# A change to a kernel

A Trainium2 kernel in raw Bass. Each change is traced through the code before it is run; then its result is given, and at the end why.

## The inputs

The reference program's inputs, by name, type and shape:

~~~text
x: float32 [64, 32, 128]
ctx_2048: float32 [64, 257, 256]
L0_xattn_w_qkv: float32 [384, 128]
L0_xattn_w_proj: float32 [128, 128]
L0_xattn_b_proj: float32 [128]
L0_attn_time_maa_x: float32 [1, 1, 128]
L0_attn_time_maa_w: float32 [1, 1, 128]
L0_attn_time_maa_k: float32 [1, 1, 128]
L0_attn_time_maa_v: float32 [1, 1, 128]
L0_attn_time_maa_r: float32 [1, 1, 128]
L0_attn_time_maa_g: float32 [1, 1, 128]
L0_attn_time_maa_w1: float32 [128, 160]
L0_attn_time_maa_w2: float32 [5, 32, 128]
L0_attn_time_decay: float32 [1, 1, 128]
L0_attn_time_decay_w1: float32 [128, 64]
L0_attn_time_decay_w2: float32 [64, 128]
L0_attn_time_faaaa: float32 [16, 8]
L0_attn_W_r: float32 [128, 128]
L0_attn_W_k: float32 [128, 128]
L0_attn_W_v: float32 [128, 128]
L0_attn_W_g: float32 [128, 128]
L0_attn_W_o: float32 [128, 128]
L0_attn_ln_w: float32 [128]
L0_attn_ln_b: float32 [128]
L0_ffn_gate_w: float32 [128, 8]
L0_ffn_Wg: float32 [8, 128, 352]
L0_ffn_Wu: float32 [8, 128, 352]
L0_ffn_Wd: float32 [8, 352, 128]
L0_ffn_Sg: float32 [128, 176]
L0_ffn_Su: float32 [128, 176]
L0_ffn_Sd: float32 [176, 128]
~~~

## The kernel

This version passes the check below. Parts that the changes do not touch are left out, as marked.

~~~python
from contextlib import ExitStack
import concourse.bass as bass
from concourse import mybir
F32 = mybir.dt.float32
F32R = mybir.dt.float32r
ALU = mybir.AluOpType
ACT = mybir.ActivationFunctionType
AX = mybir.AxisListType
BF16 = mybir.dt.bfloat16
I32 = mybir.dt.int32
P = 128
C = 128
B = 64
N = 32
NT = B * N // P
BLK = 512
NB = B * N // BLK
TPB = BLK // P
SPB = BLK // N
# ... lines 20 to 28 left out
TM = 32
TD = 64
E = 8
# ... lines 32 to 47 left out
def perceiver_layer(nc, t, out):
# ... lines 49 to 51 left out
    with ExitStack() as whole:
        def sem(name):
            return whole.enter_context(nc.semaphore(name))
        def sb(name, shape, scope=whole):
            return scope.enter_context(nc.sbuf_tensor(name, shape, F32))
        psum = whole.enter_context(nc.psum_tensor("psum", [P, 8, BLK], F32))
        bank = [psum[:, i, :] for i in range(8)]
# ... lines 59 to 71 left out
        same_head = sb("same_head", [P, P])
# ... lines 73 to 76 left out
        mix_w2_last = sb("mix_w2_last", [TD + TM, C])[TD:TD + TM, :]
        decay_w1 = sb("decay_w1", [P, TD])
        decay_w2 = sb("decay_w2", [TD, C])
        w_time = sb("w_time", [P, 5, C])
# ... lines 81 to 102 left out
        def ln_vector(v, which, x_ready=None):
            at = NB * which
            def centre(n):
# ... lines 106 to 109 left out
                v.wait_ge(s_ln_sum, at + n + 1)
                nc.vector.tensor_scalar(ln_negmean[:, tiles], ln_sum[:, tiles], -1.0 / C, None, ALU.mult).then_inc(s_ln_negmean, 1)
                v.wait_ge(s_ln_negmean, at + n + 1)
# ... lines 113 to 115 left out
            def variance(n):
                tiles = slice(TPB * n, TPB * n + TPB)
                v.wait_ge(s_ln_sq, at + n + 1)
                nc.vector.tensor_reduce(ln_sqsum[:, tiles], x_sq[:, tiles, :], AX.X, ALU.add).then_inc(s_ln_sqsum, 1)
                v.wait_ge(s_ln_sqsum, at + n + 1)
                nc.vector.tensor_scalar(ln_var[:, tiles], ln_sqsum[:, tiles], 1.0 / C, LN_EPS,
                                        ALU.mult, ALU.add).then_inc(s_ln_var, 1)
            def normalise_rows(n):
                tiles = slice(TPB * n, TPB * n + TPB)
                v.wait_ge(s_ln_rstd, at + n + 1)
                nc.vector.tensor_tensor(x_cen[:, tiles, :], x_cen[:, tiles, :],
                                        ln_rstd[:, tiles].unsqueeze(2).broadcast_to([P, TPB, C]),
                                        ALU.mult).then_inc(s_ln_norm, 1)
            centre(0)
            for n in range(NB):
                if n + 1 < NB:
                    centre(n + 1)
                variance(n)
# ... lines 134 to 141 left out
        def ln_scalar_evacuate(act, which, banks, blocks):
            for n in blocks:
                act.wait_ge(s_ln_turned, NB * which + n + 1)
                nc.scalar.copy(ln_T[:, BLK * n:BLK * n + BLK], bank[banks[n % 2]][:]).then_inc(s_ln_T, 1)
# ... lines 146 to 159 left out
        with ExitStack() as scope:
# ... lines 161 to 182 left out
            pT = sb("pT", [P, 2, 2, BLK], scope)
            pT_own = sb("pT_own", [P, 2, BLK], scope)
# ... lines 185 to 234 left out
            def own_rows(n, q):
                r = q % 2
                return v_own_pairs[64 * r:64 * r + N, SPB // 2 * n + q // 2:SPB // 2 * (n + 1):2, :]
# ... lines 238 to 260 left out
            def _(sp):
# ... lines 262 to 289 left out
                sp.dma_start(decay_w1[:], t["L0_attn_time_decay_w1"]).then_inc(s_time_w_in, 16)
                sp.dma_start(decay_w2[:], t["L0_attn_time_decay_w2"]).then_inc(s_time_w_in, 16)
                for k, name in enumerate(["W_r", "W_k", "W_v", "W_g", "W_o"]):
                    sp.dma_start(w_time[:, k, :], t["L0_attn_" + name]).then_inc(s_time_w_in, 16)
                for k, name in enumerate(["time_maa_x", "time_maa_w", "time_maa_k", "time_maa_v", "time_maa_r",
# ... lines 295 to 300 left out
                def expert_weights(turn):
                    if turn == 1:
                        sp.dma_start(w_gate[:], t["L0_ffn_Wg"].rearrange("e h i -> h e i")).then_inc(s_ffn_w_in, 16)
                    elif turn == 2:
                        sp.dma_start(w_up[:], t["L0_ffn_Wu"].rearrange("e h i -> h e i")).then_inc(s_ffn_w_in, 16)
                    elif turn == 3:
                        for k, (start, size) in enumerate(expert_chunks(I)):
                            sp.dma_start(w_down[:].rearrange("p (e k c) -> p e k c", e=E, c=C)[0:size, :, k, :],
                                         t["L0_ffn_Wd"][:, start:start + size, :].rearrange("e i c -> i e c")).then_inc(s_ffn_w_in, 16)
                    else:
# ... lines 311 to 313 left out
                        for k, (start, size) in enumerate(expert_chunks(IS)):
# ... lines 315 to 330 left out
            def _(pool):
# ... lines 332 to 359 left out
                g.tensor_copy(same_head[:].rearrange("p (h d) -> p h d", h=H),
# ... lines 361 to 363 left out
                def ready_q(b, par):
                    n = b // SPB if isinstance(b, int) else None
# ... lines 366 to 370 left out
                    g.tensor_tensor(q_heads[:, par], qT[:, queries_of(b)].unsqueeze(1).broadcast_to([P, HG, N]),
                                    head_in_group_scaled[:].unsqueeze(2).broadcast_to([P, HG, N]), ALU.mult)
                    g.tensor_copy(kT[:, par, NCTX - 1:KEYS], k_own[:, bass.ds(b, 1), :].rearrange("p a n -> p (a n)")).then_inc(s_ready_q, 1)
                def ready_v(b, u):
# ... lines 375 to 380 left out
                    g.tensor_tensor(v_now[:, u // 2], v_own[:, bass.ds(b * (C // 2), C)].unsqueeze(1).broadcast_to([P, 2, C]),
                                    own_row[:].unsqueeze(2).broadcast_to([P, 2, C]), ALU.mult).then_inc(s_ready_v, 2)
                def spread(b, par):
# ... lines 384 to 386 left out
                    g.tensor_tensor(inv_spread[:, par].rearrange("p (g h d) -> p g h d", g=G, h=HG),
                                    quad_of[:].unsqueeze(1).unsqueeze(3).broadcast_to([P, G, HG, D]),
                                    inv_sum[:, par].unsqueeze(2).unsqueeze(3).broadcast_to([P, G, HG, D]),
                                    ALU.mult).then_inc(s_spread, 1)
                def normalise(b, par):
                    pool.wait_ge(s_o_rows, b + 1)
                    g.tensor_tensor(o_masked[:], o_rows[:, par, 0:P].rearrange("p (h n) -> p h n", h=HG),
                                    head_in_group[:].unsqueeze(2).broadcast_to([P, HG, N]), ALU.mult).then_inc(s_o_steps, 1)
# ... lines 395 to 400 left out
                    g.tensor_tensor(attn_T[:, queries_of(b)], o_sum[:], o_rows[:, par, P:P + N], ALU.mult).then_inc(s_attn, 1)
# ... lines 402 to 422 left out
            def _(act):
                def projected(n):
                    act.wait_ge(s_proj, 3 * n + 1)
                    nc.scalar.copy(qT[:, BLK * n:BLK * n + BLK], bank[2][:]).then_inc(s_qT, 1)
                    act.wait_ge(s_proj, 3 * n + 2)
                    nc.scalar.copy(k_own[:, SPB * n:SPB * n + SPB, 0:N],
# ... lines 429 to 486 left out
            def _(pe):
# ... lines 488 to 493 left out
                def project(n):
                    cols = slice(BLK * n, BLK * n + BLK)
# ... lines 496 to 507 left out
                    for k in range(TPB):
                        last = pe.matmul(bank[4 + n % 2][:, C * k:C * k + C], ln_T[:, BLK * n + P * k:BLK * n + P * k + P],
# ... lines 510 to 513 left out
                for n in range(NB):
                    project(n)
                def keys(b, u):
# ... lines 517 to 534 left out
                def values(b, u, par):
# ... lines 536 to 543 left out
                    for c in range(KC):
                        for gr in range(G):
                            rows = slice(N * gr, N * gr + N)
                            pe.matmul(O_OUT[rows, :], v_in[:, u, c, rows],
                                      pT[:, par, gr // 2, P * (2 * (gr % 2) + c):P * (2 * (gr % 2) + c) + P],
                                      start=(c == 0), stop=False, skip_group_check=True)
                    for gr in range(G):
                        rows = slice(N * gr, N * gr + N)
                        pe.matmul(O_OUT[rows, :], v_now[0:OWN_ROWS, u // 2, par, rows],
# ... lines 553 to 556 left out
                keys(0, 0)
                keys(1, 1)
                pe.wait_ge(s_masks_dve, 2)
                def step(b, u):
                    par = u % 2
                    if exists(b):
# ... lines 563 to 569 left out
                        for gr in range(G):
                            rows = slice(N * gr, N * gr + N)
                            last = pe.matmul(bank[S_BANK[gr]][:, 0:KEYS],
                                             q_heads[rows, par].rearrange("p h n -> p (h n)"),
                                             kT[rows, par, :], start=True, stop=True)
                        last.then_inc(s_scores, 1)
                    if exists(b - 1):
# ... lines 577 to 581 left out
                        elif b == 1:
# ... lines 583 to 585 left out
                    if exists(b + 2):
                        keys(b + 2, (u + 2) % NSLOT)
# ... lines 588 to 597 left out
                for n in range(NB):
# ... lines 599 to 601 left out
                    for k in range(TPB):
                        last = pe.matmul(bank[n % 2][:, C * k:C * k + C], attn_T[:, BLK * n + P * k:BLK * n + P * k + P],
# ... lines 604 to 606 left out
            def _(v):
# ... lines 608 to 611 left out
                nc.vector.tensor_scalar(head_in_group_scaled[:], head_in_group[:], float(D) ** -0.5, None,
                                        ALU.mult).then_inc(s_masks_dve, 1)
# ... lines 614 to 616 left out
                nc.vector.tensor_scalar(same_head_mean[:], same_head[:], 1.0 / D, None, ALU.mult).then_inc(s_masks_dve, 1)
# ... lines 618 to 638 left out
                        if not first(b, 3):
                            v.wait_ge(s_pv, b - 2)
                        nc.vector.tensor_copy(pT[:, 1 - par, 1, :], bank[PT_BANK[1]]).then_inc(s_pT1_out, 1)
                        v.wait_ge(s_own_T, b)
                        nc.vector.tensor_copy(pT_own[0:OWN_ROWS, 1 - par, :], OWN_BANK[0:OWN_ROWS, :]).then_inc(s_own_out, 1)
                over_sequences(v, step)
                for n in range(NB):
                    v.wait_ge(s_proj_out, n + 1)
                    tiles = slice(TPB * n, TPB * n + TPB)
                    nc.vector.tensor_tensor(x_sq[:, tiles, :], bank[n % 2][:].rearrange("p (t c) -> p t c", c=C),
                                            b_rows[:].unsqueeze(1).broadcast_to([P, TPB, C]), ALU.add).then_inc(s_proj_bias, 1)
                    v.wait_ge(s_proj_bias, n + 1)
                    nc.vector.tensor_tensor(x_res[:, tiles, :], x_res[:, tiles, :], x_sq[:, tiles, :], ALU.add).then_inc(s_x1, 1)
        w_split = {(name, part): whole.enter_context(nc.sbuf_tensor(f"{name}_{part}", shape, F32R))
                   for name, shape in (("gate", [P, E, I]), ("up", [P, E, I]), ("shared_gate", [P, IS]), ("shared_up", [P, IS]))
                   for part in ("high", "low")}
        s_w_high = sem("s_w_high")
        s_w_low = sem("s_w_low")
        def weight_parts(name, e):
            routed, shared = {"gate": (w_gate, ws_gate), "up": (w_up, ws_up)}[name]
            if e < E:
                return routed[:, e, :], w_split[name, "high"][:, e, :], w_split[name, "low"][:, e, :]
            return shared[:], w_split["shared_" + name, "high"][:], w_split["shared_" + name, "low"][:]
        splits = [(name, e) for e in range(E + 1) for name in ("gate", "up")]
# ... lines 663 to 669 stand in the diff
            diff = tile("diff", [P, 2, BLK])
            mixed_x = tile("mixed_x", [P, BLK])
            mix_hidden = tile("mix_hidden", [P, BLK])
# ... lines 673 to 685 stand in the diff
            y_norm, y_affine, y_gated, decay_exp = [x_cen[:, TPB * k:TPB * k + TPB, :].rearrange("p t c -> p (t c)")
                                                    for k in range(4)]
            names = """s_params_turned s_params s_centre s_diff s_mixed_x s_hidden s_hidden_out
                s_mix s_mix_out s_mixed s_dhidden s_dexp s_decay
                s_recep s_key s_value s_gate s_decayed s_pair s_part s_y
                s_y_cen s_y_sq s_var s_y_log s_y_rstd s_y_norm s_y_affine s_y_gated s_out s_x2""".split()
            (s_params_turned, s_params, s_centre, s_diff, s_mixed_x, s_hidden, s_hidden_out,
# ... lines 693 to 739 stand in the diff
                g = nc.gpsimd
                ln_gpsimd(pool, 1)
                g.memset(gn_eps[:], GN_EPS)
                g.tensor_tensor(centre[:], ident[:], same_head_mean[:], ALU.subtract).then_inc(s_centre, 1)
# ... lines 744 to 775 stand in the diff
                        if n:
                            pool.wait_ge(s_out, n)
                        g.tensor_tensor(y_gated[:], y_affine[:], gate[:, par], ALU.mult).then_inc(s_y_gated, 1)
            @block.scalar
            def _(act):
                ln_scalar_square(act, 1, range(NB - 1))
                ln_scalar_evacuate(act, 1, (0, 1), [0])
                ln_scalar_square(act, 1, [NB - 1])
                ln_scalar_evacuate(act, 1, (0, 1), range(1, NB))
                act.wait_ge(s_params_turned, 1)
                nc.scalar.copy(params[:], bank[2][:, 0:NPAR]).then_inc(s_params, 1)
                for s in order:
                    n = s[1]
                    par = n % 2
                    if s[0] == "hidden":
                        act.wait_ge(s_hidden, n + 1)
                        if n:
                            act.wait_ge(s_mix, 5 * n)
# ... lines 794 to 801 stand in the diff
                        elif s[2] == "r":
                            if n >= 2:
                                act.wait_ge(s_pair, lag_no(n - 1, 0))
                            nc.scalar.copy(recep[:, par], source).then_inc(s_recep, 1)
                        elif s[2] == "k":
                            if n >= 2:
                                act.wait_ge(s_pair, lag_no(n - 1, 0))
                            nc.scalar.copy(key[:, par], source).then_inc(s_key, 1)
                        elif s[2] == "v":
                            if n >= 2:
                                act.wait_ge(s_part, lag_no(n - 1, 0))
                            nc.scalar.copy(value[:, par], source).then_inc(s_value, 1)
                        elif s[2] == "decay2":
                            nc.scalar.activation(decay_exp[:], source, ACT.Exp,
# ... lines 816 to 830 stand in the diff
                        if n:
                            act.wait_ge(s_y_norm, n)
                        nc.scalar.copy(y_cen[:], Y).then_inc(s_y_cen, 1)
                        if n:
                            act.wait_ge(s_var, n)
                        nc.scalar.activation(y_sq[:], Y, ACT.Square).then_inc(s_y_sq, 1)
                    elif s[0] == "variance":
                        act.wait_ge(s_var, n + 1)
                        act.wait_ge(s_centre, 1)
                        if n:
                            act.wait_ge(s_y_norm, n)
                        nc.scalar.activation(y_rstd[:], POST, ACT.Ln, bias=gn_eps[:]).then_inc(s_y_log, 1)
                        act.wait_ge(s_y_log, n + 1)
                        nc.scalar.activation(y_rstd[:], y_rstd[:], ACT.Exp, scale=-0.5).then_inc(s_y_rstd, 1)
                    elif s[0] == "norm":
                        act.wait_ge(s_y_norm, n + 1)
                        if n:
                            act.wait_ge(s_y_gated, n)
                        nc.scalar.activation(y_affine[:], y_norm[:], ACT.Identity, scale=params[:, PAR_LN_W:PAR_LN_W + 1],
                                             bias=params[:, PAR_LN_B:PAR_LN_B + 1]).then_inc(s_y_affine, 1)
            @block.tensor
            def _(pe):
# ... lines 853 to 871 stand in the diff
                    if s[0] == "hidden":
                        pe.wait_ge(s_mixed_x, n + 1)
                        if n == 0:
# ... lines 875 to 881 stand in the diff
                        f = s[2]
                        m = mix_no(n, f)
                        pe.wait_ge(s_hidden_out, n + 1)
                        if m >= 2:
                            pe.wait_ge(s_mix_out, m - 1)
                        rows = slice(TM * f, TM * f + TM)
# ... lines 888 to 910 stand in the diff
                            pe.wait_ge(s_centre, 1)
                            if n:
                                pe.wait_ge(s_y_sq, n)
                        pe.wait_ge(s_part, lag_no(n, lag) + 1)
                        pe.matmul(Y.rearrange(SEQ, n=N)[:, :, lag:N], centre[:],
                                  part[:, lag_no(n, lag) % RING, 0:SPB * (N - lag)].rearrange(SEQ, n=N - lag),
                                  start=(lag == 0), stop=(lag == N - 1)).then_inc(s_y, 1)
                    elif s[0] == "variance":
                        pe.wait_ge(s_y_sq, n + 1)
                        if n:
                            pe.wait_ge(s_x2, n)
                        pe.matmul(POST, same_head_mean[:], y_sq[:], start=True, stop=True).then_inc(s_var, 1)
                    elif s[0] == "output":
                        pe.wait_ge(s_y_log, n + 1)
                        pe.wait_ge(s_y_gated, n + 1)
                        for k in range(TPB):
                            last = pe.matmul(POST[:, C * k:C * k + C], y_gated[:, P * k:P * k + P], w_time[:, W_O, :],
                                             start=True, stop=True)
                        last.then_inc(s_out, 1)
            @block.vector
            def _(v):
                ln_vector(v, 1)
                v.wait_ge(s_params, 1)
                for s in order:
                    n = s[1]
                    par = n % 2
                    cols = slice(BLK * n, BLK * n + BLK)
                    if s[0] == "shift":
                        v.wait_ge(s_ln_T, NB + n + 1)
                        x = ln_T[:, cols].rearrange(SEQ, n=N)
                        dx = diff[:, par].rearrange(SEQ, n=N)
                        if n >= 2:
                            v.wait_ge(s_mix_out, 5 * (n - 1))
                        nc.vector.tensor_tensor(dx[:, :, 1:N], x[:, :, 0:N - 1], x[:, :, 1:N], ALU.subtract)
                        nc.vector.tensor_scalar(dx[:, :, 0:1], x[:, :, 0:1], -1.0, None, ALU.mult).then_inc(s_diff, 1)
                        v.wait_ge(s_diff, n + 1)
                        if n:
# ... lines 948 to 954 stand in the diff
                        v.wait_ge(s_mix, m + 1)
                        if m >= 2:
                            v.wait_ge(s_mixed, m - 1)
                        nc.vector.scalar_tensor_tensor(mix_part[:, m % 2, :], bank[MIX[m % 2]], params[:, k:k + 1],
                                                       diff[:, par], ALU.add, ALU.mult).then_inc(s_mix_out, 1)
                    elif s[0] == "pair":
                        lag = s[2]
                        if lag == 0:
# ... lines 963 to 990 stand in the diff
                        v.wait_ge(s_y_rstd, n + 1)
# ... lines 992 to 998 stand in the diff
                                                POST.rearrange("p (t c) -> p t c", c=C), ALU.add).then_inc(s_x2, 1)
        w_flat = {key: w[:].rearrange("p e i -> p (e i)") for key, w in w_split.items() if key[0] in ("gate", "up")}
        x_rows = nc.dram_tensor("x_rows", (TOKENS, C), F32, kind="Internal").ap()
        y_rows = nc.dram_tensor("y_rows", (P + TOP * TOKENS + NTILE * SLOTS, C), F32, kind="Internal").ap()
        x_rows_tiles = x_rows.rearrange("(t p) c -> p t c", p=P)
        y_rows_tiles = y_rows[P:P + TOP * TOKENS, :].rearrange("(m t p) c -> p m t c", p=P, m=TOP)
        with ExitStack() as scope:
            def tile(name, shape, dtype=F32):
                return scope.enter_context(nc.sbuf_tensor(name, shape, dtype))
            NTK = TOP * NT
            CHUNK = 8
            NCHUNK = NTK // CHUNK
            NXS = 11
            NYS = 12
            GROUP = 8
            PIECES = expert_chunks(IS)
            DOWN = expert_chunks(I)
            rank = tile("rank", [P, E])
            segment = tile("segment", [P, E, NT])
            ahead = tile("ahead", [P, P], BF16)
            all_ones = tile("all_ones", [P, P], BF16)
            row_no = tile("row_no", [P, P], BF16)
            tile_no = tile("tile_no", [P, NTILE], BF16)
            tile_no_e = tile("tile_no_e", [1, NTILE, E])
# ... lines 1023 to 1060 left out
            sh_silu = tile("sh_silu", [P, 2, BLK])
            sh_up = tile("sh_up", [P, 2, BLK])
            sh_hidden = tile("sh_hidden", [P, NB, len(PIECES), BLK])
# ... lines 1064 to 1068 left out
            y_in = [w[:].rearrange("p e i -> p (e i)")[:, BLK * TOP * k:BLK * TOP * (k + 1)]
                    .rearrange("p (m t c) -> p m t c", m=TOP, t=TPB) for w in (w_gate, w_up) for k in range(2)]
            rest = 2 * TOP * BLK
# ... lines 1072 to 1137 left out
            def _(pool):
# ... lines 1139 to 1143 left out
                def low_part(n):
                    cols = slice(BLK * n, BLK * n + BLK)
                    pool.wait_ge(s_ln_T, 2 * NB + n + 1)
                    pool.wait_ge(s_x_high, n + 1)
                    g.tensor_tensor(x_low[:, cols], ln_T[:, cols], x_high[:, cols].bitcast(F32), ALU.subtract).then_inc(s_x_low, 1)
                def shared_hidden(n):
                    for k, (start, size) in enumerate(PIECES):
# ... lines 1151 to 1153 left out
                        g.tensor_tensor(sh_hidden[0:size, n, k, :], sh_silu[0:size, q % 2, :], sh_up[0:size, q % 2, :],
                                        ALU.mult).then_inc(s_sh_hidden, 1)
                def token_part(c):
                    k = slice(CHUNK * c, CHUNK * c + CHUNK)
                    pool.wait_ge(s_tile_hot, c + 1)
                    g.tensor_tensor(tile_token[:, k, :], tile_hot[:, k, :],
                                    token_tile_no[:, k].unsqueeze(2).broadcast_to([P, CHUNK, NTILE]),
                                    ALU.mult).then_inc(s_tile_token, 1)
# ... lines 1162 to 1190 left out
                def gather(i):
                    slot = i % NXS
                    if i >= NXS:
                        pool.wait_ge(s_xs_turned, i - NXS + 1)
                    g.indirect_dma_start(xs[:, slot, :], None, x_rows,
                                         bass.IndirectOffsetOnAxis(ap=source_row[:, i:i + 1].bitcast(mybir.dt.uint32),
                                                                   axis=0)).then_inc(s_xs[slot], 16)
                def scatter(i):
                    slot = i % NYS
                    pool.wait_ge(s_ex_out, i + 1)
                    g.indirect_dma_start(y_rows, bass.IndirectOffsetOnAxis(ap=dest_row[:, i:i + 1].bitcast(mybir.dt.uint32), axis=0),
                                         ys[:, slot, :], None).then_inc(s_ys[slot], 16)
# ... lines 1203 to 1213 left out
            def _(act):
                def evacuate(n):
                    cols = slice(BLK * n, BLK * n + BLK)
# ... lines 1217 to 1219 left out
                def shared_parts(n):
                    for k, (start, size) in enumerate(PIECES):
# ... lines 1222 to 1273 left out
            def _(pe):
                pe.wait_ge(s_ffn_w_in, 16 * FFN_W_DMAS)
                pe.wait_ge(s_w_high, len(splits))
                pe.wait_ge(s_w_low, len(splits))
# ... lines 1278 to 1284 left out
                def shared_product(out, name, start, size, n):
                    _, high, low = weight_parts(name, E)
                    cols = slice(BLK * n, BLK * n + BLK)
                    pe.matmul(out, high[:, start:start + size], x_high[:, cols], start=True, stop=False)
                    pe.matmul(out, high[:, start:start + size], x_low[:, cols], start=False, stop=False)
                    return pe.matmul(out, low[:, start:start + size], x_high[:, cols], start=False, stop=True)
                def shared_up(n):
                    pe.wait_ge(s_x_low, n + 1)
                    for k, (start, size) in enumerate(PIECES):
# ... lines 1294 to 1300 left out
                def shared_down(n):
                    pe.wait_ge(s_sh_hidden, len(PIECES) * (n + 1))
                    for k in range(TPB):
                        for c, (start, size) in enumerate(PIECES):
# ... lines 1305 to 1345 left out
                def owners(first):
                    return nc.values_load_multi_w_load_instructions(
                        tile_owner[0:1, first:min(first + GROUP, NTILE)], engines=(mybir.EngineType.PE,), min_val=0, max_val=E - 1,
                        skip_runtime_bounds_check_because="a sum of at most E - 1 ones, clamped")[1]
# ... lines 1350 to 1357 left out
                def expert_product(out, name, i, col):
                    cols = bass.ds(col, I)
                    pe.matmul(out, xs_high[:, i % 2, :], w_flat[name, "high"][:, cols], start=True, stop=False)
                    pe.matmul(out, xs_high[:, i % 2, :], w_flat[name, "low"][:, cols], start=False, stop=False)
                    return pe.matmul(out, xs_low[:, i % 2, :], w_flat[name, "high"][:, cols], start=False, stop=True)
# ... lines 1363 to 1370 left out
                def turn_hidden(i):
# ... lines 1372 to 1374 left out
                    for c, (start, size) in enumerate(DOWN):
                        last = pe.transpose(HT_BANK[0:size, P * c:P * c + P], ex_hidden[:, i % 2, start:start + size], ident[:])
                    last.then_inc(s_ex_turned, 1)
                def expert_down(i, col):
# ... lines 1379 to 1381 left out
                    for c, (start, size) in enumerate(DOWN):
# ... lines 1383 to 1402 left out
            def _(v):
# ... lines 1404 to 1416 left out
                step(nc.vector.tensor_tensor(is_best[:], is_best[:], ranks, ALU.mult))
                step(nc.vector.tensor_reduce(best_rank[:], is_best[:], AX.X, ALU.max))
                step(nc.vector.tensor_tensor(hot[:, 0], is_best[:], over_experts(best_rank), ALU.is_equal))
                step(nc.vector.scalar_tensor_tensor(others[:], hot[:, 0], -3e38, LOGITS, ALU.mult, ALU.add))
                step(nc.vector.tensor_reduce(second[:], others[:], AX.X, ALU.max))
                step(nc.vector.tensor_tensor(is_second[:], others[:], over_experts(second), ALU.is_equal))
                step(nc.vector.tensor_tensor(is_second[:], is_second[:], ranks, ALU.mult))
# ... lines 1424 to 1426 left out
                step(nc.vector.tensor_tensor(gap[:], second[:], best[:], ALU.subtract))
                assert done[0] == TOP_GAP
                v.wait_ge(s_counts, 1)
                step(nc.vector.tensor_tensor_scan(reach[:].rearrange("p e t -> p (e t)"), segment[:].rearrange("p e t -> p (e t)"),
                                                  TOTAL, 0.0, ALU.mult, ALU.add))
                step(nc.vector.tensor_scalar(padded[:], reach[:, :, NT - 1], float(SLOTS - 1), None, ALU.add))
                step(nc.vector.tensor_scalar(tiles_of[:], padded[:], 7, None, ALU.arith_shift_right))
                step(nc.vector.tensor_tensor_scan(tiles_end[:], segment[:, 0, 1:1 + E], tiles_of[:], 0.0, ALU.mult, ALU.add))
                step(nc.vector.tensor_tensor(base[:], tiles_end[:], tiles_of[:], ALU.subtract))
                step(nc.vector.scalar_tensor_tensor(place[:], base[:].unsqueeze(1).broadcast_to([P, NT, E]), float(SLOTS),
                                                    reach[:].rearrange("p e t -> p t e"), ALU.mult, ALU.add))
                step(nc.vector.tensor_tensor(place[:], place[:], BEFORE, ALU.add))
                step(nc.vector.tensor_tensor(chosen[:], hot[:], place[:].unsqueeze(1).broadcast_to([P, TOP, NT, E]), ALU.mult))
# ... lines 1440 to 1461 left out
                step(nc.vector.scalar_tensor_tensor(spare_dest[:], INVERSE, 0.0, spare_row[:], ALU.is_equal, ALU.mult))
                step(nc.vector.tensor_tensor(dest_row[:], spare_dest[:], INVERSE, ALU.add))
                assert done[0] == TOP_DEST
                def low_part(i):
# ... lines 1466 to 1468 left out
                    nc.vector.tensor_tensor(xs_low[:, i % 2, :], bank[XT_BANK[i % 2]][:, 0:P], xs_high[:, i % 2, :].bitcast(F32),
                                            ALU.subtract).then_inc(s_xs_low, 1)
                def hidden(i):
# ... lines 1472 to 1475 left out
                    nc.vector.tensor_tensor(ex_hidden[:, i % 2, :], ex_silu[:, i % 2, :], bank[U_BANK[i % 2]][:, 0:I],
                                            ALU.mult).then_inc(s_ex_hidden, 1)
# ... lines 1478 to 1483 left out
                for i in range(NTILE + 2):
                    if i + 1 < NTILE:
                        low_part(i + 1)
                    if i < NTILE:
                        hidden(i)
# ... lines 1489 to 1493 left out
                step(nc.vector.tensor_tensor(prob[:, 1], gap_exp[:], prob[:, 0], ALU.mult))
                assert done[0] == TOP_PROB
                for n in range(NB):
                    rows = x_res[:, TPB * n:TPB * n + TPB, :]
                    v.wait_ge(s_sh_down, n + 1)
                    nc.vector.tensor_tensor(rows, bank[SH_DOWN[n]].rearrange("p (t c) -> p t c", c=C), rows,
                                            ALU.add).then_inc(s_sh_added, 1)
                v.wait_ge(s_sh_added, NB)
                for n in range(NB):
                    v.wait_ge(s_x_in[n], 16 + 16 * TOP)
                    for k in range(TPB):
                        row = x_res[:, TPB * n + k, :]
                        last = nc.vector.scalar_tensor_tensor(row, y_in[n][:, 0, k, :], prob[:, 0, TPB * n + k:TPB * n + k + 1],
                                                              row, ALU.mult, ALU.add)
                    last.then_inc(s_y_first, 1)
                    v.wait_ge(s_y_first, n + 1)
                    for k in range(TPB):
                        row = x_res[:, TPB * n + k, :]
                        last = nc.vector.scalar_tensor_tensor(row, y_in[n][:, 1, k, :], prob[:, 1, TPB * n + k:TPB * n + k + 1],
                                                              row, ALU.mult, ALU.add)
# ... lines 1514 to 1521 left out
def kernel(**inputs):
# ... lines 1523 to 1528 left out
    for name in _INS:
        a = _np.ascontiguousarray(inputs[name])
        arrays[f"in_{name}"] = a
        handles[name] = nc.dram_tensor(f"in_{name}", a.shape, _mybir.dt.from_np(a.dtype), kind="ExternalInput").ap()
    out = nc.dram_tensor("out_0", (B, N, C), F32, kind="ExternalOutput").ap()
# ... lines 1534 to 1536 left out
~~~

## The check

Each version is built for the chip and then run in the instruction-level simulator with its race detector on. The run must end, and the outputs must be finite and agree with the reference within bounds. A version can fail by a data race, a semaphore race, a deadlock, NaN or inf, wrong values, a read of memory that it has not written, or a refusal by the build. The simulator fills memory that was never written with NaN and refuses most reads of bytes that still belong to an earlier tile.

## Change 1, to the kernel above

~~~diff
--- before.py
+++ after.py
@@ -663,7 +663,8 @@
         with ExitStack() as scope:
             def tile(name, shape):
                 return sb(name, shape, scope)
-            RING = 3
+            RING = 4
+            AHEAD = 2
             params = tile("params", [P, NPAR])
             gn_eps = tile("gn_eps", [P, 1])
             centre = tile("centre", [P, C])
@@ -673,13 +674,13 @@
             small_hidden = tile("small_hidden", [TD + TM, BLK])
             decay_hidden, mix_hidden_last = small_hidden[0:TD, :], small_hidden[TD:TD + TM, :]
             mix_part = tile("mix_part", [P, 2, BLK])
-            mixed = tile("mixed", [P, 2, 5, BLK])
+            mixed = tile("mixed", [P, 5, BLK])
             decay = tile("decay", [P, 2, BLK])
             recep = tile("recep", [P, 2, BLK])
             key = tile("key", [P, 2, BLK])
             gate = tile("gate", [P, 2, BLK])
             value = tile("value", [P, 2, BLK])
-            decayed = tile("decayed", [P, RING, BLK])
+            decayed = tile("decayed", [P, 2, BLK])
             pair = tile("pair", [P, RING, BLK])
             part = tile("part", [P, RING, BLK])
             y_cen, y_sq, y_rstd = [x_sq[:, TPB * k:TPB * k + TPB, :].rearrange("p t c -> p (t c)") for k in range(3)]
@@ -693,47 +694,57 @@
              s_mix, s_mix_out, s_mixed, s_dhidden, s_dexp, s_decay,
              s_recep, s_key, s_value, s_gate, s_decayed, s_pair, s_part, s_y,
              s_y_cen, s_y_sq, s_var, s_y_log, s_y_rstd, s_y_norm, s_y_affine, s_y_gated, s_out, s_x2) = [sem(n) for n in names]
-            s_prod = sem("s_prod")
+            s_project = sem("s_project")
+            s_sum = sem("s_sum")
             HIDDEN, HIDDEN_LAST, MIX = bank[0], bank[1], (2, 3)
-            PROD, Y, POST = (4, 5), bank[6], bank[7]
-            SEQ, WITHIN = "p (s n) -> p s n", N
-            MIX_ORDER = (1, 3, 2, 0, 4)
+            PROJECT, SUM, Y, POST = (0, 1), (4, 5), bank[6], bank[7]
+            SEQ = "p (s n) -> p s n"
+            MIX_ORDER = (0, 3, 1, 2, 4)
+            PROJECT_ORDER = ("decay1", "r", "k", "decay2", "v", "g")
+            READ_BY = ("decay1", "k", "v", "r", "g")
+            LAGS = N * NB
             def mix_no(n, f):
                 return 5 * n + MIX_ORDER.index(f)
-            def mixing(n):
-                return [("hidden", n)] + [("mix", n, f) for f in MIX_ORDER]
+            def project_no(n, k):
+                return 6 * n + PROJECT_ORDER.index(k)
+            def project_bank(n, k):
+                return bank[PROJECT[project_no(n, k) % 2]]
             def lag_no(n, lag):
                 return N * n + lag
-            order = [("shift", 0)] + mixing(0)
-            for n in range(NB):
-                order += [("project", n, "r"), ("project", n, "k")]
-                if n:
-                    order += [("part", n - 1, N - 1), ("y", n - 1, N - 2)]
-                order += [("project", n, "v"), ("pair", n, 0)]
-                if n:
-                    order += [("y", n - 1, N - 1), ("centre", n - 1)]
-                order += [("project", n, "decay1"), ("pair", n, 1), ("part", n, 0), ("project", n, "decay2"), ("project", n, "g")]
-                for lag in range(2, N):
-                    order += [("pair", n, lag), ("part", n, lag - 1), ("y", n, lag - 2)]
-                    if n:
-                        order += [(name, n - 1) for name, when in (("variance", 2), ("norm", 4), ("gated", 5), ("output", 7))
-                                  if lag == when]
-                    if n + 1 < NB:
-                        if lag == 3:
-                            order.append(("shift", n + 1))
-                        if lag in (5, 7, 8, 10, 11, 13):
-                            order.append(mixing(n + 1)[(5, 7, 8, 10, 11, 13).index(lag)])
-            order += [("part", NB - 1, N - 1), ("y", NB - 1, N - 2), ("y", NB - 1, N - 1)]
-            order += [(name, NB - 1) for name in ("centre", "variance", "norm", "gated", "output")]
-            split_at = {("pair", q // 5, 3 * (q % 5) + 1): q for q in range(len(splits))}
-            prod_no = {}
-            for s in order:
-                if s[0] == "project":
-                    prod_no[(s[2], s[1])] = len(prod_no)
-                elif s[0] == "pair":
-                    prod_no[s] = len(prod_no)
-            def prod_bank(key_):
-                return bank[PROD[prod_no[key_] % 2]]
+            def decayed_no(n, lag):
+                return (N - 2) * n + lag - 2
+            order = [("shift", 0), ("hidden", 0)]
+            for f in MIX_ORDER:
+                order += [("mix", 0, f), ("mix_part", 0, f), ("mixed", 0, f)]
+                if f == 3:
+                    order.append(("project", 0, "decay1"))
+                if f == 1:
+                    order += [("project", 0, "r"), ("project", 0, "k")]
+                if f == 2:
+                    order += [("project", 0, "decay2"), ("project", 0, "v")]
+            order.append(("project", 0, "g"))
+            mix_slot = {6 + k: f for k, f in enumerate(MIX_ORDER)}
+            project_slot = {10: ("decay1",), 11: ("r",), 12: ("k", "decay2"), 13: ("v",), 14: ("g",)}
+            for step in range(-AHEAD, LAGS + N):
+                n, slot = step // N, step % N
+                for kind, at in (("sum", step), ("y", step - 3), ("pair", step + AHEAD), ("part", step - 1), ("decayed", step + AHEAD + 1)):
+                    if 0 <= at < LAGS and (kind != "decayed" or at % N >= 2):
+                        order.append((kind, at // N, at % N))
+                if n >= 1:
+                    order += [(kind, n - 1) for kind, when in (("centre", 2), ("variance", 4), ("norm", 5), ("gated", 7), ("output", 9),
+                                                               ("residual", 10)) if slot == when]
+                if step % 3 == 2 and step // 3 < len(splits):
+                    order.append(("split", step // 3))
+                if step >= 0 and n + 1 < NB:
+                    if slot == 2:
+                        order.append(("shift", n + 1))
+                    if slot == 4:
+                        order.append(("hidden", n + 1))
+                    if slot in mix_slot:
+                        order.append(("mix", n + 1, mix_slot[slot]))
+                    if slot - 1 in mix_slot:
+                        order += [("mix_part", n + 1, mix_slot[slot - 1]), ("mixed", n + 1, mix_slot[slot - 1])]
+                    order += [("project", n + 1, k) for k in project_slot.get(slot, ())]
             block = scope.enter_context(nc.Block())
             @block.gpsimd
             def _(pool):
@@ -744,32 +755,18 @@
                 for s in order:
                     n = s[1]
                     par = n % 2
-                    if s[0] == "mix":
+                    if s[0] == "mixed":
                         f = s[2]
                         m = mix_no(n, f)
                         pool.wait_ge(s_mix_out, m + 1)
-                        if n >= 2:
-                            pool.wait_ge(s_prod, prod_no[("pair", n - 2, N - 1)] + 1)
-                        g.tensor_tensor(mixed[:, par, f, :], mix_part[:, m % 2, :],
+                        if n:
+                            pool.wait_ge(s_project, project_no(n - 1, READ_BY[f]) + 1)
+                        g.tensor_tensor(mixed[:, f, :], mix_part[:, m % 2, :],
                                         ln_T[:, BLK * n:BLK * n + BLK], ALU.add).then_inc(s_mixed, 1)
-                    elif s[0] == "pair":
-                        lag = s[2]
-                        if lag >= 2:
-                            if lag == 2:
-                                pool.wait_ge(s_recep, n + 1)
-                                pool.wait_ge(s_decay, n + 1)
-                            else:
-                                pool.wait_ge(s_decayed, (N - 2) * n + lag - 2)
-                            if n or lag - RING >= 2:
-                                pool.wait_ge(s_pair, lag_no(n, max(lag - RING + 1, 0)))
-                            before = recep[:, par] if lag == 2 else decayed[:, (lag - 1) % RING]
-                            g.tensor_tensor(decayed[:, lag % RING].rearrange(SEQ, n=N)[:, :, lag:N],
-                                            before.rearrange(SEQ, n=N)[:, :, lag:N],
-                                            decay[:, par].rearrange(SEQ, n=N)[:, :, 1:N - lag + 1], ALU.mult).then_inc(s_decayed, 1)
-                        if s in split_at:
-                            pool.wait_ge(s_w_high, split_at[s] + 1)
-                            exact, high, low = weight_parts(*splits[split_at[s]])
-                            g.tensor_tensor(low, exact, high.bitcast(F32), ALU.subtract).then_inc(s_w_low, 1)
+                    elif s[0] == "split":
+                        pool.wait_ge(s_w_high, s[1] + 1)
+                        exact, high, low = weight_parts(*splits[s[1]])
+                        g.tensor_tensor(low, exact, high.bitcast(F32), ALU.subtract).then_inc(s_w_low, 1)
                     elif s[0] == "gated":
                         pool.wait_ge(s_y_affine, n + 1)
                         pool.wait_ge(s_gate, n + 1)
@@ -794,8 +791,8 @@
                         nc.scalar.activation(mix_hidden[:], HIDDEN[:], ACT.Tanh)
                         nc.scalar.activation(mix_hidden_last, HIDDEN_LAST[0:TM, :], ACT.Tanh).then_inc(s_hidden_out, 1)
                     elif s[0] == "project":
-                        act.wait_ge(s_prod, prod_no[(s[2], n)] + 1)
-                        source = prod_bank((s[2], n))
+                        act.wait_ge(s_project, project_no(n, s[2]) + 1)
+                        source = project_bank(n, s[2])
                         if s[2] == "decay1":
                             act.wait_ge(s_params, 1)
                             nc.scalar.activation(decay_hidden, source[0:TD, :], ACT.Tanh).then_inc(s_dhidden, 1)
@@ -816,15 +813,15 @@
                                                  bias=params[:, PAR_DECAY:PAR_DECAY + 1]).then_inc(s_dexp, 1)
                             act.wait_ge(s_dexp, n + 1)
                             if n >= 2:
-                                act.wait_ge(s_decayed, (N - 2) * (n - 1))
+                                act.wait_ge(s_decayed, decayed_no(n - 1, 2))
                             nc.scalar.activation(decay[:, par], decay_exp[:], ACT.Exp, scale=-1.0).then_inc(s_decay, 1)
                         else:
                             if n >= 2:
                                 act.wait_ge(s_y_gated, n - 1)
                             nc.scalar.activation(gate[:, par], source, ACT.Silu).then_inc(s_gate, 1)
-                    elif s in split_at:
+                    elif s[0] == "split":
                         act.wait_ge(s_ffn_w_in, 16 * FFN_W_DMAS)
-                        exact, high, low = weight_parts(*splits[split_at[s]])
+                        exact, high, low = weight_parts(*splits[s[1]])
                         nc.scalar.copy(high, exact).then_inc(s_w_high, 1)
                     elif s[0] == "centre":
                         act.wait_ge(s_y, lag_no(n + 1, 0))
@@ -853,19 +850,6 @@
                 pe.wait_ge(s_time_w_in, 16 * TIME_W_DMAS)
                 pe.transpose(bank[2][:, 0:NPAR], param_rows[:], ident[0:NPAR, 0:NPAR]).then_inc(s_params_turned, 1)
                 ln_tensor(pe, 1, (0, 1))
-                def freed_by(key_):
-                    n = key_[1]
-                    return {"decay1": (s_dhidden, n + 1), "decay2": (s_dexp, n + 1), "r": (s_recep, n + 1),
-                            "k": (s_key, n + 1), "v": (s_value, n + 1), "g": (s_gate, n + 1),
-                            "pair": (s_part, lag_no(n, key_[-1]) + 1)}[key_[0]]
-                by_no = {no: key_ for key_, no in prod_no.items()}
-                def bank_free(key_):
-                    no = prod_no[key_]
-                    if no >= 2:
-                        pe.wait_ge(*freed_by(by_no[no - 2]))
-                def product(key_, lhsT, rhs, rows=P):
-                    bank_free(key_)
-                    pe.matmul(prod_bank(key_)[0:rows, :], lhsT, rhs, start=True, stop=True).then_inc(s_prod, 1)
                 for s in order:
                     n = s[1]
                     par = n % 2
@@ -875,7 +859,8 @@
                             pe.wait_ge(s_ln_T, 2 * NB)
                             pe.wait_ge(s_params, 1)
                         else:
-                            pe.wait_ge(s_hidden_out, n)
+                            pe.wait_ge(s_value, n)
+                            pe.wait_ge(s_gate, n)
                         pe.matmul(HIDDEN, mix_w1[:, 0:4 * TM], mixed_x[:], start=True, stop=True)
                         pe.matmul(HIDDEN_LAST[0:TM, :], mix_w1[:, 4 * TM:5 * TM], mixed_x[:], start=True, stop=True).then_inc(s_hidden, 1)
                     elif s[0] == "mix":
@@ -888,23 +873,37 @@
                         w2, hid = (mix_w2[rows, :], mix_hidden[rows, :]) if f < 4 else (mix_w2_last, mix_hidden_last)
                         pe.matmul(bank[MIX[m % 2]], w2, hid, start=True, stop=True).then_inc(s_mix, 1)
                     elif s[0] == "project":
+                        if s[2] in ("decay1", "r"):
+                            pe.wait_ge(s_mix, 5 * n + 1)
+                            pe.wait_ge(s_hidden_out, n + 1)
+                        elif s[2] == "k":
+                            pe.wait_ge(s_dhidden, n + 1)
+                        elif s[2] == "decay2":
+                            pe.wait_ge(s_recep, n + 1)
+                        elif s[2] == "v":
+                            pe.wait_ge(s_key, n + 1)
+                        else:
+                            pe.wait_ge(s_dexp, n + 1)
+                        out_ = project_bank(n, s[2])
                         if s[2] == "decay1":
                             pe.wait_ge(s_mixed, mix_no(n, 0) + 1)
-                            product(("decay1", n), decay_w1[:], mixed[:, par, 0, :], TD)
+                            pe.matmul(out_[0:TD, :], decay_w1[:], mixed[:, 0, :], start=True, stop=True).then_inc(s_project, 1)
                         elif s[2] == "decay2":
                             pe.wait_ge(s_dhidden, n + 1)
-                            product(("decay2", n), decay_w2[:], decay_hidden)
+                            pe.matmul(out_, decay_w2[:], decay_hidden, start=True, stop=True).then_inc(s_project, 1)
                         else:
                             w, f = {"r": (W_R, 3), "k": (W_K, 1), "v": (W_V, 2), "g": (W_G, 4)}[s[2]]
                             pe.wait_ge(s_mixed, mix_no(n, f) + 1)
-                            product((s[2], n), w_time[:, w, :], mixed[:, par, f, :])
-                    elif s[0] == "pair":
+                            pe.matmul(out_, w_time[:, w, :], mixed[:, f, :], start=True, stop=True).then_inc(s_project, 1)
+                    elif s[0] == "sum":
                         lag = s[2]
-                        pe.wait_ge(s_pair, lag_no(n, lag) + 1)
-                        bank_free(s)
+                        q = lag_no(n, lag)
+                        pe.wait_ge(s_pair, q + 1)
+                        if q >= 2:
+                            pe.wait_ge(s_part, q - 1)
                         some = SPB * (N - lag)
-                        pe.matmul(prod_bank(s)[:, 0:some], same_head[:], pair[:, lag_no(n, lag) % RING, 0:some],
-                                  start=True, stop=True).then_inc(s_prod, 1)
+                        pe.matmul(bank[SUM[q % 2]][:, 0:some], same_head[:], pair[:, q % RING, 0:some],
+                                  start=True, stop=True).then_inc(s_sum, 1)
                     elif s[0] == "y":
                         lag = s[2]
                         if lag == 0:
@@ -948,7 +947,7 @@
                             v.wait_ge(s_hidden, n)
                         nc.vector.scalar_tensor_tensor(mixed_x[:], diff[:, par], params[:, PAR_X:PAR_X + 1],
                                                        ln_T[:, cols], ALU.mult, ALU.add).then_inc(s_mixed_x, 1)
-                    elif s[0] == "mix":
+                    elif s[0] == "mix_part":
                         f = s[2]
                         k = (PAR_W, PAR_K, PAR_V, PAR_R, PAR_G)[f]
                         m = mix_no(n, f)
@@ -963,28 +962,41 @@
                             v.wait_ge(s_recep, n + 1)
                             v.wait_ge(s_key, n + 1)
                         elif lag >= 2:
-                            v.wait_ge(s_decayed, (N - 2) * n + lag - 1)
+                            v.wait_ge(s_decayed, decayed_no(n, lag) + 1)
                         q = lag_no(n, lag)
                         if q >= RING:
-                            v.wait_ge(s_prod, prod_no[("pair", (q - RING) // N, (q - RING) % N)] + 1)
-                        out_ = pair[:, q % RING, 0:SPB * (N - lag)].rearrange(SEQ, n=N - lag)
-                        keys = key[:, par].rearrange(SEQ, n=N)[:, :, 0:N - lag]
+                            v.wait_ge(s_sum, q - RING + 1)
                         if lag == 0:
                             nc.vector.scalar_tensor_tensor(pair[:, q % RING], recep[:, par], params[:, PAR_BONUS:PAR_BONUS + 1],
                                                            key[:, par], ALU.mult, ALU.mult).then_inc(s_pair, 1)
                         else:
-                            reached = recep[:, par] if lag == 1 else decayed[:, lag % RING]
-                            nc.vector.tensor_tensor(out_, reached.rearrange(SEQ, n=N)[:, :, lag:N], keys, ALU.mult).then_inc(s_pair, 1)
+                            near = recep[:, par] if lag == 1 else decayed[:, lag % 2]
+                            nc.vector.tensor_tensor(pair[:, q % RING, 0:SPB * (N - lag)].rearrange(SEQ, n=N - lag),
+                                                    near.rearrange(SEQ, n=N)[:, :, lag:N],
+                                                    key[:, par].rearrange(SEQ, n=N)[:, :, 0:N - lag], ALU.mult).then_inc(s_pair, 1)
+                    elif s[0] == "decayed":
+                        lag = s[2]
+                        if lag == 2:
+                            v.wait_ge(s_recep, n + 1)
+                            v.wait_ge(s_decay, n + 1)
+                        else:
+                            v.wait_ge(s_decayed, decayed_no(n, lag))
+                        near = recep[:, par] if lag == 2 else decayed[:, (lag - 1) % 2]
+                        nc.vector.tensor_tensor(decayed[:, lag % 2].rearrange(SEQ, n=N)[:, :, lag:N],
+                                                near.rearrange(SEQ, n=N)[:, :, lag:N],
+                                                decay[:, par].rearrange(SEQ, n=N)[:, :, 1:N - lag + 1],
+                                                ALU.mult).then_inc(s_decayed, 1)
                     elif s[0] == "part":
                         lag = s[2]
                         q = lag_no(n, lag)
-                        v.wait_ge(s_prod, prod_no[("pair", n, lag)] + 1)
-                        v.wait_ge(s_value, n + 1)
+                        v.wait_ge(s_sum, q + 1)
+                        if lag == 0:
+                            v.wait_ge(s_value, n + 1)
                         if q >= RING:
                             v.wait_ge(s_y, q - RING + 1)
                         some = SPB * (N - lag)
                         nc.vector.tensor_tensor(part[:, q % RING, 0:some].rearrange(SEQ, n=N - lag),
-                                                prod_bank(("pair", n, lag))[:, 0:some].rearrange(SEQ, n=N - lag),
+                                                bank[SUM[q % 2]][:, 0:some].rearrange(SEQ, n=N - lag),
                                                 value[:, par].rearrange(SEQ, n=N)[:, :, 0:N - lag], ALU.mult).then_inc(s_part, 1)
                     elif s[0] == "norm":
                         v.wait_ge(s_y_cen, n + 1)
@@ -992,7 +1004,7 @@
                         if n:
                             v.wait_ge(s_y_affine, n)
                         nc.vector.tensor_tensor(y_norm[:], y_cen[:], y_rstd[:], ALU.mult).then_inc(s_y_norm, 1)
-                    elif s[0] == "output":
+                    elif s[0] == "residual":
                         v.wait_ge(s_out, n + 1)
                         tiles = slice(TPB * n, TPB * n + TPB)
                         nc.vector.tensor_tensor(x_res[:, tiles, :], x_res[:, tiles, :],
~~~

### Trace

1. The diff in order.
- Constants: `RING` 3 to 4, new `AHEAD = 2`.
- Tiles: `mixed` loses its parity axis, becoming [P,5,BLK]. `decayed` has two slots. `pair` and `part` have four.
- Semaphores and banks: `s_prod` becomes `s_project` and `s_sum`. Projections use banks 0/1 (shared with HIDDEN), sums use 4/5.
- Schedule: `order` is rebuilt from a loop over `step`, with its own "mix_part", "mixed", "sum", "decayed", "split" and "residual" entries.
- Pool: "mixed" waits on `s_project`, the decay products leave it, and "split" is indexed by `s[1]`.
- new project waits, the bound for `decay` written with `decayed_no`, and "split" by `s[1]`.
- PE: `bank_free` and `product` go; explicit waits and a "sum" arm come in.
- Vector: "decayed" arrives, and the waits of pair and part change.

2. Sizes. NB = 64*32/512 = 4, TPB = 4, SPB = 16, LAGS = 128. The loop runs `step` from -2 to 159. In bytes per partition, `mixed` falls from 20480 to 10240 and `decayed` from 6144 to 4096; `pair` and `part` each grow by 2048. The net is a shrink, so space is no concern.

3. Can the pair/sum/part chain stall? At step 0 the entries are sum(0), pair(2), decayed(3), with pair(0) and pair(1) placed at steps -2 and -1. PE sum(q) needs `s_pair` q+1 and `s_part` q-1. Vector part(q-1) at step q needs sum(q-1), issued one step earlier. At q = 40, pair(42) waits `s_sum` 39, which is sum(38), issued at step 38. part(39) waits `s_y` 36, which is y(35), issued at step 38. At the end, part(127) is at step 128 and y(127) at step 130. Each wait names earlier work, so no cycle appears here.

4. Do four slots hold? pair(q) overwrites the slot of q-4 after `s_sum` reaches q-3, meaning that sum(q-4) has finished. part(q) waits for y(q-4) likewise. Bank SUM[q%2] is rewritten after part(q-2). These three reuses close on their printed waits.

5. Is a two-slot `decayed` enough? decayed(lag) replaces lag-2. Step L-3 emits decayed(L), after pair(L-1), so pair(L-2) stands earlier on Vector. It also waits for decayed(L-1), issued after pair(L-2). The Trainium skill says that VectorE is strict FIFO but that same-engine read-after-write needs a semaphore; `v.wait_ge(s_decayed, decayed_no(n, lag))` supplies it. For `decay`, ACT at n = 2 waits for decayed_no(1,2) = 30, all thirty products of block 0. Sound.

6. Projection banks: order decay1, r, k, decay2, v, g alternates 0,1,0,1,0,1. k waits for `s_dhidden`, decay2 for `s_recep`, v for `s_key`, g for `s_dexp`; each is the reader of the previous occupant. decay1 and r wait for `s_hidden_out`. Next block's hidden waits for `s_value` n and `s_gate` n. No same-bank conflict is left.

7. `mixed` with no parity: the write for field f waits for the previous block's project in `READ_BY[f]`. READ_BY is indexed 0 decay1, 1 k, 2 v, 3 r, 4 g, agreeing with the PE table. Block 1 slots: mixed(0) at 7, mixed(3) at 8, mixed(1) at 9, mixed(2) at 10, mixed(4) at 11; projects run from 10 to 14. It holds.

8. Which steps emit a split? The line is `if step % 3 == 2 and step // 3 < len(splits):`. `len(splits)` is 9*2 = 18. Step 2 gives split 0, step 5 gives split 1, step 53 gives split 17, step 56 gives 18 and is refused. The loop starts at -2, however. Step -2: -2 % 3 is 1, nothing. Step -1: -1 % 3 is 2 in Python and -1 // 3 is -1, which is below 18. There is no lower bound, and `step >= 0` guards only the later block. So `("split", -1)` enters the order, before split 0, making 19 splits.

9. What does that entry do? On ACT: after `s_ffn_w_in`, `splits[-1]` is ("up", 8), the shared up weights; `nc.scalar.copy(high, exact).then_inc(s_w_high, 1)` writes them. On Pool: `pool.wait_ge(s_w_high, s[1] + 1)` is a wait for 0, which passes at once. Pool then reads `exact` and `high.bitcast(F32)` of ("up", 8).

10. Does another path order those two? Pool's last earlier wait is in mixed(0,4), on `s_mix_out`. ACT reaches its split after project(0,"g"), which needs PE's matmul, which needs `s_mixed` from that same Pool instruction. Pool's increment precedes its split instruction, so it orders nothing about the split. Pool therefore can read `high` before or while ACT writes it. The bytes of `high` have no earlier writer under that name, so the read is also of unwritten or stale data.

11. The shift spreads to real splits. Split 0 on Pool waits for 1, already met by the extra ACT copy; ACT's split 0 copy is increment 2. In the middle, split 8 waits for 9, while its copy is increment 10. At the end, split 17 waits for 18, while its copy is increment 19. Each Pool subtraction thus races with its own high copy. The next phase's PE waits for `len(splits)` = 18 on both semaphores while 19 arrive; that one may be covered by the block's end, which does not help inside this block.

12. Weighing. The arithmetic chain, banks and ring reuse close. The missing order between ACT's write of `high` and Pool's read of it holds on every schedule, for all 19 entries. Competing signs are an unwritten read at the first Pool split and wrong low parts later, but both stem from the unordered pair that the race detector looks for. All semaphore counts are reachable, with surplus increments, so no hang is indicated. The forecast is a data race on the `w_split` tensors.

Verdict before the run: it fails with a data race (chance of passing: 4 in 100).

### Result

The version read memory that it had not written, or went out of bounds.

~~~text
RuntimeError: Attempt to read data for sbuf tensor shared_up_high (id: 71) accessed memory that's potentially conflicting with
  - attn_T (line 56, 
~~~

## Trying a fix

Steps 8 to 10 of the trace found this fault: at step -1 the unguarded line emits `("split", -1)`, so Pool waits for 0 and reads the high part of `splits[-1]`, ("up", 8). That is the tensor `shared_up_high` (id: 71) in the message, which is cut after "line 56". A lower bound on `step` is needed.

~~~diff
--- before.py
+++ after.py
@@ -734,5 +734,5 @@
                     order += [(kind, n - 1) for kind, when in (("centre", 2), ("variance", 4), ("norm", 5), ("gated", 7), ("output", 9),
                                                                ("residual", 10)) if slot == when]
-                if step % 3 == 2 and step // 3 < len(splits):
+                if step % 3 == 2 and 0 <= step // 3 < len(splits):
                     order.append(("split", step // 3))
                 if step >= 0 and n + 1 < NB:
~~~

With the lower bound, `order` holds splits 0 to 17 only, ACT's copy k is increment k + 1 of `s_w_high`, and Pool waits for exactly that. Both counts end at 18, as PE expects. The open risk is a fault hidden so far: the two-slot `decayed`, the hidden bank reuse, or a transitive order that the race detector does not follow. The printed waits traced for these appear to close, so passing is likely. Chance of passing: 77 in 100.

The patched version passed the check.

The run confirms that the lower bound is enough to pass the check; the patched version was not run on a chip. The patch cures the fault: 18 entries remain, and the wait for split k again counts its own copy. It gives up no overlap and no part of the change, only a duplicate split. No printed line shows another place to mend: the other early entries are held by `0 <= at < LAGS`, `n >= 1` or `step >= 0`.

## Why change 1 failed

A wait for a count of 0 orders nothing. Before the change, `split_at` took its indices from `range(len(splits))`, so the smallest wait was for 1.

A chip would be exposed too (not run). The extra pair's low part is rewritten by split 17, but the extra increment lets every later Pool subtraction start before its own high copy has finished, which can leave a wrong low part for splits 0 to 16. Split 17 only copies again the values that the extra entry has already written to its high part.

The trace in hindsight. The forecast was wrong in kind, not in place. Steps 8 and 9 hold.

Step 12 ranked the outcomes wrongly. It assumed that the race detector would speak first, though step 10 had already written that `high` has "no earlier writer under that name". Step 10 also left the order open with "before or while ACT writes it". The code narrows this: Pool goes straight from `mixed` (0, 4) to the split, whereas ACT's copy lies behind the "g" matmul, its Silu and `act.wait_ge(s_ffn_w_in, 16 * FFN_W_DMAS)`. So Pool very likely reads first, and the stated refusal of bytes of an earlier tile meets that first read.

The shift in step 11 is real and counted correctly: 19 increments against waits made for 18. It is a second effect of the same entry, and the patched version does not have it. The ring, bank and `mixed` counts in steps 2 to 7 stand.

To carry over. When a software-pipelined loop starts at a negative step, evaluate each modulo and floor-division guard at the negative values, and the semaphore threshold each yields. If a wait falls to 0 before a buffer's first write and the reader can get there first, an unwritten or stale read may be reported in place of a race.
